# A change to a kernel

A Trainium2 kernel in raw Bass. Each change is traced through the code before it is run; then its result is given, and at the end why.

## The inputs

From the reference program:

~~~python
kernel_name = 'mk_perceiver_d1_seqx_r2_cd80c0'
~~~

The reference program's inputs, by name, type and shape:

~~~text
x: float32 [2, 128, 1024]
ctx_1024: float32 [2, 2048, 512]
mask_BxS2_bf1: bool [2, 2048]
L0_xattn_Wq: float32 [1024, 2048]
L0_xattn_Wk: float32 [512, 1024]
L0_xattn_Wv: float32 [512, 1024]
L0_xattn_Wo: float32 [2048, 1024]
L0_attn_mask: int32 [2, 1, 1024]
L0_attn_in_proj_w: float32 [8512, 1024]
L0_attn_conv_w: float32 [4352, 1, 4]
L0_attn_conv_b: float32 [4352]
L0_attn_A_log: float32 [64]
L0_attn_dt_bias: float32 [64]
L0_attn_D: float32 [64]
L0_attn_norm_w: float32 [4096]
L0_attn_out_proj_w: float32 [1024, 4096]
L0_ffn_gate_w: float32 [16, 1024]
L0_ffn_w1: float32 [16, 1408, 1024]
L0_ffn_w2: float32 [16, 1024, 704]
L0_ffn_shared_w1: float32 [2816, 1024]
L0_ffn_shared_w2: float32 [1024, 1408]
~~~

## The kernel

This version passes the check below. Parts that the changes do not touch are left out, as marked.

~~~python
from contextlib import ExitStack
import concourse.bass as bass
from concourse import mybir
ALU = mybir.AluOpType
ACT = mybir.ActivationFunctionType
AX = mybir.AxisListType
F32 = mybir.dt.float32
F32R = mybir.dt.float32r
U8 = mybir.dt.uint8
P = 128
BATCH, SEQ, DM = 2, 128, 1024
KD = DM // P
TOK = BATCH * SEQ
CTX, DC = 2048, 512
KC = DC // P
HD = 128
# ... lines 17 to 19 left out
LOWEST = -3.0e38
INTER, NST, SSM_H, HP = 4096, 128, 64, 64
XB = INTER // P
EXPERTS, TOPK, EI = 16, 6, 704
# ... lines 24 to 30 stand in the diff
        self.eng, self.sem, self.base, self.n = eng, sem, base, 0
    def link(self, ins):
        self.n += 1
        ins.then_inc(self.sem, 1)
        self.eng.wait_ge(self.sem, self.base + self.n)
# ... lines 36 to 39 left out
def split3(pe, out, pairs, first, last):
    n = len(pairs)
    for i, ((sh, sl), (mh, ml)) in enumerate(pairs):
        pe.matmul(out, sh, mh, start=first and i == 0, stop=False)
# ... lines 44 to 50 stand in the diff
        @block.sync
        def _(sp):
            if load_x is not None:
                for b in range(BATCH):
                    sp.dma_start(t.x_res[:, b, :], load_x[b]).then_inc(x_in, 16)
        @block.vector
        def _(dve):
            c = Chain(dve, chain, 5 * round_)
            if load_x is not None:
                dve.wait_ge(x_in, 16 * BATCH)
            c.link(dve.memset(t.eps[:, :], EPS))
            for b in range(BATCH):
                for h in range(2):
                    ins = dve.bn_stats(t.stats[:, b, h, :], t.x_res[:, b, h * HALF:(h + 1) * HALF])
                c.link(ins)
                dve.bn_aggr(t.meanvar[:, b, :], t.stats[:, b, :, :]).then_inc(var_ready, 1)
# ... lines 67 to 73 stand in the diff
                    n = 2 * b + g
                    dve.wait_ge(hi_written, four + n + 1)
                    bank = t.bank[n][:, :].rearrange("p (k s) -> p k s", k=4)
                    at = (slice(None), slice(4 * g, 4 * g + 4), slice(b * SEQ, (b + 1) * SEQ))
                    dve.tensor_tensor(t.xn_lo[at], bank, t.xn_hi[at].bitcast(F32),
                                      ALU.subtract).then_inc(lo_written, 1)
        @block.scalar
        def _(act):
# ... lines 82 to 85 left out
            for b in range(BATCH):
                for g in range(2):
                    n = 2 * b + g
                    act.wait_ge(turned, four + n + 1)
                    bank = t.bank[n][:, :].rearrange("p (k s) -> p k s", k=4)
                    act.activation(t.xn_hi[:, 4 * g:4 * g + 4, b * SEQ:(b + 1) * SEQ], bank,
                                   ACT.Copy).then_inc(hi_written, 1)
        @block.tensor
        def _(pe):
            for b in range(BATCH):
                pe.wait_ge(xn_ready, two + b + 1)
                for g in range(2):
# ... lines 98 to 101 left out
                    mm.then_inc(turned, 1)
def attention_block(nc, sem, ctx_in, mask, Wq, Wk, Wv, Wo, t, a):
    LOOP = KVH - 1
    ctx_loaded = [sem("ctx_loaded0"), sem("ctx_loaded1")]
    ctx_turned, ctx_hi, ctx_lo = (sem(f"ctx_{x}") for x in ("turned", "hi", "lo"))
# ... lines 107 to 114 left out
        sem(x) for x in ("scores_filled", "scores_read", "negmax_ready", "exp_done"))
# ... lines 116 to 120 left out
    S = [t.bank[3], t.bank[4]]
    J = [t.bank[5], t.bank[6]]
    PTB = [S[0], S[1], J[1]]
    R = t.bank[7]
# ... lines 125 to 128 left out
    with nc.Block() as block:
        @block.sync
        def _(sp):
            def load_kv(n, g):
                sp.wait_ge(kv_lo, n + 1)
                for i, w in enumerate((Wk, Wv)):
                    src = w.rearrange("(k p) n -> p k n", p=P)[:, :, bass.ds(g * HD, HD)]
                    sp.dma_start(a.kv_nat[:, i, :, :], src).then_inc(kv_loaded, 16)
            def load_wq(n, g, first=False):
# ... lines 138 to 140 left out
                src = Wq.rearrange("(k p) n -> p k n", p=P)[:, :, bass.ds(g * 2 * HD, 2 * HD)]
                sp.dma_start(a.w_nat[:, :].rearrange("p (k n) -> p k n", k=KD), src).then_inc(wq_loaded, 16)
            def load_wo(n, g, last=False):
# ... lines 144 to 147 left out
                src = Wo.rearrange("(m p) n -> p m n", p=P)[:, bass.ds(g * 2, 2), :]
                sp.dma_start(a.w_nat[:, :].rearrange("p (j n) -> p j n", j=2), src).then_inc(wo_loaded, 16)
            for b in range(BATCH):
# ... lines 151 to 154 left out
                for i in range(SB // 2):
# ... lines 156 to 160 left out
                    dst = a.w_nat[:, (i % 2) * DM:(i % 2 + 1) * DM].rearrange("p (r c) -> p r c", r=2)
                    src = ctx_in[b, i * 2 * P:(i + 1) * 2 * P, :].rearrange("(r p) c -> p r c", p=P)
                    sp.dma_start(dst, src).then_inc(ctx_loaded[i % 2], 16)
# ... lines 164 to 172 left out
        def _(pool):
            def lo_of(lo, nat, hi, sem_done):
                pool.tensor_tensor(lo, nat, hi.bitcast(F32), ALU.subtract).then_inc(sem_done, 1)
# ... lines 176 to 184 left out
            pool.sem_inc(kv_lo, 1)
            pool.sem_inc(wq_lo, 1)
            pool.sem_inc(wo_lo, 2)
# ... lines 188 to 371 left out
        def _(pe):
# ... lines 373 to 434 left out
            def broadcast_inverse(n):
                pe.wait_ge(diag_ready, 2 * n + 2)
                pe.wait_ge(vt_lo, CH * n + CH)
                pe.matmul(R[:, 0:2 * SEQ], t.ones[:, :], a.diag[:, :], start=True, stop=True).then_inc(rb_filled, 1)
            def weigh_values(n):
# ... lines 440 to 448 left out
                def weigh(r):
                    pe.wait_ge(pt_lo, GR * n + r + 2)
                    pairs = [((a.v_hi[:, 2 * r + q, :], a.v_lo[:, 2 * r + q, :]),
                              (a.pt_hi[:, r % 3, q * 2 * SEQ:(q + 1) * 2 * SEQ],
                               a.pt_lo[:, r % 3, q * 2 * SEQ:(q + 1) * 2 * SEQ])) for q in range(2)]
                    return split3(pe, PVB[:, 0:2 * SEQ], pairs, r == 0, r == GR - 1)
# ... lines 455 to 475 left out
            pe.sem_inc(out_filled, 1)
            pe.sem_inc(v_filled, 1)
            pe.sem_inc(vt_filled, 2)
            for b in range(BATCH):
# ... lines 480 to 484 left out
                for i in range(SB):
# ... lines 486 to 492 left out
                    half = a.w_nat[:, (i // 2 % 2) * DM + (i % 2) * DC:(i // 2 % 2) * DM + (i % 2 + 1) * DC]
# ... lines 494 to 511 left out
T_CREDIT, LO_CREDIT = 12, 2
class Turn:
    def __init__(self, sem, t, f, name, slots):
        self.t, self.f = t, f
        self.turned, self.hi, self.lo = sem(name + "_turned"), sem(name + "_hi"), sem(name + "_lo")
        self.loaded = [[sem(f"{name}_loaded{w}_{s}") for s in range(slots)] for w in range(3)]
    def tensor(self, pe, m, w, s, loaded):
        pe.wait_ge(self.loaded[w][s], loaded)
        for half in range(2):
            pe.wait_ge(self.lo, 6 * m + (2 * w + half + 1))
            for r in range(4):
                mm = pe.transpose(self.t.bank[4 + half][:, r * P:(r + 1) * P],
                                  self.f.nat[:, s, w, (4 * half + r) * P:(4 * half + r + 1) * P],
                                  self.t.ident[:, :])
            mm.then_inc(self.turned, 1)
    def scalar(self, act, m, w, s):
        for half in range(2):
            act.wait_ge(self.turned, 6 * m + (2 * w + half + 1 + T_CREDIT))
            act.activation(self.f.w_hi[:, s, w, half * HALF:(half + 1) * HALF],
                           self.t.bank[4 + half][:, :], ACT.Copy).then_inc(self.hi, 1)
    def vector(self, dve, m, w, s):
        for half in range(2):
            at = (slice(None), s, w, slice(half * HALF, (half + 1) * HALF))
            dve.wait_ge(self.hi, 6 * m + (2 * w + half + 1))
            dve.tensor_tensor(self.f.w_lo[at], self.t.bank[4 + half][:, :],
                              self.f.w_hi[at].bitcast(F32), ALU.subtract).then_inc(self.lo, 1)
    def stage_free(self, sp, m):
# ... lines 539 to 561 stand in the diff
    turned, hi_w, lo_w = sem("head_turned"), sem("head_hi"), sem("head_lo")
    projected, copied, conved, tanhed, bc_ready = (sem(f"head_{x}") for x in ("proj", "copied", "conved", "tanhed", "bc"))
    g_filled, zdt_ready, exp_dt, w_ready, ln_dt, a_ready, padded, m_zeroed = (
        sem(f"head_{x}") for x in ("g", "zdt", "expdt", "w", "lndt", "a", "padded", "mzero"))
    chain, dtT_ready = sem("head_chain"), sem("head_dtT")
    BANKS = [0, 1, 2, 3, 4]
    with nc.Block() as block:
        @block.sync
        def _(sp):
            r0 = 2 * INTER
            for w, (r, n) in enumerate(((r0, P), (r0 + P, P), (r0 + 2 * P, SSM_H))):
                sp.dma_start(nat[0:n, 0, w, :], in_proj[r:r + n, :]).then_inc(tiles[w], 16)
# ... lines 574 to 576 left out
            for j in range(2):
                src = bc(D.rearrange("(a i two) -> a two i", a=1, two=2)[:, j, :], 0, HP)
                sp.dma_start(m.dcol[j * HP:(j + 1) * HP, :], src, allow_slow_non_contiguous=True).then_inc(consts, 16)
# ... lines 580 to 588 left out
        def _(act):
            for q in range(5):
                act.wait_ge(turned, q + 1)
                w, half = q // 2, q % 2
                act.activation(wh[:, 0, w, half * HALF:(half + 1) * HALF], t.bank[q][:, :],
                               ACT.Copy).then_inc(hi_w, 1)
            act.wait_ge(padded, 1)
            for n in range(2):
# ... lines 597 to 599 left out
                act.activation(m.xpad[:, :, 3:3 + SEQ], t.bank[5 + n][:, 0:TOK].rearrange("p (b s) -> p b s", b=BATCH),
                               ACT.Copy).then_inc(copied, 1)
# ... lines 602 to 611 left out
            act.activation(m.a_hi[:, :, :], m.a[:, :, :], ACT.Copy).then_inc(ln_dt, 1)
        @block.vector
        def _(dve):
            c = Chain(dve, chain)
            for q in range(5):
                dve.wait_ge(hi_w, q + 1)
                w, half = q // 2, q % 2
                at = (slice(None), 0, w, slice(half * HALF, (half + 1) * HALF))
                dve.tensor_tensor(wl[at], t.bank[q][:, :], wh[at].bitcast(F32), ALU.subtract).then_inc(lo_w, 1)
# ... lines 621 to 623 left out
            for n in range(2):
# ... lines 625 to 629 left out
                dve.scalar_tensor_tensor(m.bc[:, n, :], m.th[:, :], 1.0, m.z[:, :], ALU.add,
                                         ALU.mult).then_inc(bc_ready, 1)
# ... lines 632 to 634 left out
            dve.scalar_tensor_tensor(m.nabs[:, :, :], m.zdt[:, :, :], -1.0, m.zdt[:, :, :], ALU.mult, ALU.min).then_inc(zdt_ready, 1)
# ... lines 636 to 650 left out
            dve.scalar_tensor_tensor(m.a[:, :, :], m.zdt[:, :, :], -1.0,
                                     bc(m.ea[:, :].rearrange("p (a h) -> p a h", a=1), 1, BATCH),
                                     ALU.mult, ALU.mult).then_inc(a_ready, 1)
# ... lines 654 to 662 left out
        def _(pe):
            for w in range(3):
                n = SSM_H if w == 2 else P
                pe.wait_ge(tiles[w], 16)
                for half in range(1 if w == 2 else 2):
# ... lines 668 to 672 left out
                    mm.then_inc(turned, 1)
            for w in range(2):
                pe.wait_ge(lo_w, 2 * w + 2)
                ks = [slice(k * P, (k + 1) * P) for k in range(KD)]
# ... lines 677 to 694 left out
def conv(dve, c, m, i, done):
    z = m.z[:, :].rearrange("p (b s) -> p b s", b=BATCH)
    def col(k):
        return m.convw[:, bass.ds(i, 1), k:k + 1].rearrange("p a k -> p (a k)")
    c.link(dve.tensor_scalar(z, m.xpad[:, :, 0:SEQ], col(0), m.convb[:, bass.ds(i, 1)], ALU.mult, ALU.add))
    for k in range(1, 4):
        ins = dve.scalar_tensor_tensor(z, m.xpad[:, :, k:k + SEQ], col(k), z, ALU.mult, ALU.add)
# ... lines 702 to 705 left out
def mixer_block(nc, sem, in_proj, out_proj, t, m):
    T = Turn(sem, t, m, "mix", 2)
    XBK, GBK = t.bank[6], t.bank[7]
    x_filled, x_copied, conved, tanh_x, xs_ready = (sem("mix_" + x) for x in ("x", "xcopied", "conved", "tanhx", "xs"))
    xt_filled, xdt_ready, atri_ready, s_filled, exp_done, m_ready = (
        sem("mix_" + x) for x in ("xt", "xdt", "atri", "s", "exp", "m"))
    gate_filled, tanh_g, sg_ready, y_filled, y_ready, ynw_ready, sq_done = (
        sem("mix_" + x) for x in ("gate", "tanhg", "sg", "y", "yready", "ynw", "sq"))
    yn_hi, yn_lo, mixed, sum_filled, var_ready, std_ready, rstd_ready = (
# ... lines 715 to 718 left out
    with nc.Block() as block:
        @block.sync
        def _(sp):
            def load(i, s):
# ... lines 723 to 725 left out
                src = out_proj.rearrange("(h p) i -> p h i", p=P)[:, :, bass.ds(i * P, P)]
# ... lines 727 to 731 left out
        def _(pool):
            def scan_weights(i):
                tri = bc(bc(t.tri[:, :].rearrange("p (x y l) -> p x y l", x=1, y=1), 1, BATCH), 2, 2)
                for dst, src in ((m.atri_hi, m.a_hi[:, :, :].bitcast(F32)), (m.atri_lo, m.a_lo[:, :, :])):
                    col = bc(src[:, :, bass.ds(i * 2, 2)].rearrange("p b (j l) -> p b j l", l=1), 3, SEQ)
                    ins = pool.tensor_tensor(dst[:, :].rearrange("p (b j l) -> p b j l", b=BATCH, j=2), tri, col, ALU.mult)
                ins.then_inc(atri_ready, 1)
            def step(i, last=False):
# ... lines 740 to 742 left out
                pool.tensor_tensor(m.mt[:, :].rearrange("p (b j l) -> p b j l", b=BATCH, j=2), ev, gm,
                                   ALU.mult).then_inc(m_ready, 1)
# ... lines 745 to 751 left out
            pool.sem_inc(sq_done, 1)
# ... lines 753 to 759 left out
        def _(act):
            def copy_x(i):
                act.wait_ge(x_filled, i + 1)
                act.wait_ge(conved, i + 1)
                act.activation(m.xpad[:, :, 3:3 + SEQ], XBK[:, 0:TOK].rearrange("p (b s) -> p b s", b=BATCH),
                               ACT.Copy).then_inc(x_copied, 1)
# ... lines 766 to 768 left out
            def step(i, u, last=False):
                act.wait_ge(s_filled, i + 1)
                act.activation(m.e[:, :], GBK[:, :], ACT.Exp).then_inc(exp_done, 1)
                if not last:
                    T.scalar(act, i + 1, 0, 1 - u)
                act.wait_ge(gate_filled, i + 1)
                act.activation(m.thg[:, :], GBK[:, 0:TOK], ACT.Tanh, scale=0.5).then_inc(tanh_g, 1)
# ... lines 776 to 778 left out
                act.activation(m.yn_hi[:, :], m.ynw[:, :], ACT.Copy).then_inc(yn_hi, 1)
# ... lines 780 to 795 left out
        def _(dve):
            def make_x(i):
                dve.wait_ge(tanh_x, i + 1)
                dve.scalar_tensor_tensor(m.xs[:, :], m.th[:, :], 1.0, m.z[:, :], ALU.add,
                                         ALU.mult).then_inc(xs_ready, 1)
# ... lines 801 to 803 left out
            def step(i, u, last=False):
                dve.wait_ge(xt_filled, i + 1)
                for j in range(2):
                    at = slice(j * HP, (j + 1) * HP)
                    ins = dve.tensor_tensor(
# ... lines 809 to 811 left out
                ins.then_inc(xdt_ready, 1)
# ... lines 813 to 816 left out
                dve.scalar_tensor_tensor(m.sg[:, :], m.thg[:, :], 1.0, GBK[:, 0:TOK], ALU.add,
                                         ALU.mult).then_inc(sg_ready, 1)
# ... lines 819 to 822 left out
                dve.scalar_tensor_tensor(m.ynw[:, :], m.y[:, :], m.normw[:, bass.ds(i, 1)], m.sg[:, :], ALU.mult,
                                         ALU.mult).then_inc(ynw_ready, 1)
                if not last:
                    T.vector(dve, i + 1, 1, 1 - u)
                dve.wait_ge(yn_hi, i + 1)
                dve.tensor_tensor(m.yn_lo[:, :], m.ynw[:, :], m.yn_hi[:, :].bitcast(F32),
                                  ALU.subtract).then_inc(yn_lo, 1)
# ... lines 830 to 833 left out
            dve.sem_inc(T.lo, LO_CREDIT)
            dve.sem_inc(conved, 1)
            dve.sem_inc(sg_ready, 1)
# ... lines 837 to 846 left out
            dve.tensor_scalar(m.var[:, :], XBK[:, 0:BATCH], 0.25 / INTER, None, ALU.mult).then_inc(var_ready, 1)
# ... lines 848 to 851 left out
            for b in range(BATCH):
                for h in range(2):
                    at = slice(h * HALF, (h + 1) * HALF)
                    dve.scalar_tensor_tensor(t.x_res[:, b, at], t.bank[2 * b + h][:, :], m.rstd[:, b:b + 1],
                                             t.x_res[:, b, at], ALU.mult, ALU.add)
        @block.tensor
# ... lines 858 to 864 stand in the diff
                pe.wait_ge(xs_ready, i + 1)
                for b in range(BATCH):
                    mm = pe.transpose(XBK[:, b * P:(b + 1) * P], m.xs[:, b * SEQ:(b + 1) * SEQ], t.ident[:, :])
# ... lines 868 to 870 left out
                pe.matmul(GBK[:, :], t.after[:, :], m.atri_hi[:, :], start=True, stop=False)
                pe.matmul(GBK[:, :], t.after[:, :], m.atri_lo[:, :], start=False, stop=True).then_inc(s_filled, 1)
                if not last:
# ... lines 874 to 880 stand in the diff
                    for j in range(2):
                        at = (2 * b + j) * SEQ
                        mm = pe.matmul(XBK[:, b * SEQ:(b + 1) * SEQ], m.xdt[:, b, j, :], m.mt[:, at:at + SEQ],
                                       start=j == 0, stop=j == 1)
                mm.then_inc(y_filled, 1)
                if not last:
                    T.tensor(pe, i + 1, 1, 1 - u, landed)
                    pe.wait_ge(y_ready, i + 1)
                    project_x(i + 1, 1 - u)
# ... lines 890 to 900 stand in the diff
            with pe.Fori(0, STEPS // W - 1) as r:
                for u in range(W):
                    step(r, u)
# ... lines 904 to 906 left out
            for b in range(BATCH):
                mm = pe.matmul(XBK[:, b:b + 1], m.sumsq[:, b * SEQ:(b + 1) * SEQ], t.ones[:, 0:1],
                               start=True, stop=True)
            mm.then_inc(sum_filled, 1)
def router_block(nc, sem, gate_w, t, r):
    loaded, turned, gw_hi, gw_lo = (sem("rt_" + x) for x in ("loaded", "turned", "hi", "lo"))
    logits_filled, max_ready, exp_done, comb_ready, comb_turned, combT_ready, spread, spread_read = (
# ... lines 914 to 940 stand in the diff
            act.activation(r.gw_hi[:, :], t.bank[0][:, 0:KD * EXPERTS], ACT.Copy).then_inc(gw_hi, 1)
            for b in range(BATCH):
                act.wait_ge(max_ready, 1)
# ... lines 944 to 946 left out
            act.activation(r.combT[:, :], t.bank[7][0:EXPERTS, 0:TOK], ACT.Copy).then_inc(combT_ready, 1)
            for n in range(TILES // 2):
                act.wait_ge(spread, n + 1)
                act.activation(r.comb[:, 2 * n:2 * n + 2, :], t.bank[n % 4 + 3][:, :].rearrange("p (a s) -> p a s", a=2),
                               ACT.Copy).then_inc(spread_read, 1)
        @block.vector
        def _(dve):
            c = Chain(dve, chain)
            dve.wait_ge(gw_hi, 1)
            dve.tensor_tensor(r.gw_lo[:, :], t.bank[0][:, 0:KD * EXPERTS], r.gw_hi[:, :].bitcast(F32),
                              ALU.subtract).then_inc(gw_lo, 1)
            dve.wait_ge(logits_filled, 1)
            dve.tensor_copy(r.logitT[:, :], t.bank[1][0:EXPERTS, 0:TOK]).then_inc(logitT_ready, 1)
# ... lines 960 to 962 left out
            dve.tensor_scalar(r.negmax[:, :], r.negmax[:, :], -1.0, None, ALU.mult).then_inc(max_ready, 1)
# ... lines 964 to 966 left out
            for b in range(BATCH):
                c.link(dve.tensor_scalar(r.prob[:, b, :], r.prob[:, b, :], r.psum[:, b:b + 1], None, ALU.mult))
                pj = bc(r.prob[:, b, :].rearrange("p (a j) -> p a j", a=1), 1, EXPERTS)
                pe_ = bc(r.prob[:, b, :].rearrange("p (e a) -> p e a", a=1), 2, EXPERTS)
                c.link(dve.tensor_tensor(r.eq[:, :, :], pj, pe_, ALU.is_equal))
                c.link(dve.tensor_tensor(r.eq[:, :, :], r.eq[:, :, :], r.ltri[:, :, :], ALU.mult))
                c.link(dve.tensor_tensor(r.gt[:, :, :], pj, pe_, ALU.is_gt))
                c.link(dve.tensor_tensor(r.gt[:, :, :], r.gt[:, :, :], r.eq[:, :, :], ALU.add))
                c.link(dve.tensor_reduce(r.rank[:, :], r.gt[:, :, :], AX.X, ALU.add))
                dve.scalar_tensor_tensor(r.weight[:, b, :], r.rank[:, :], TOPK - 0.5, r.prob[:, b, :], ALU.is_lt,
# ... lines 977 to 983 stand in the diff
            mm.then_inc(turned, 1)
            pe.wait_ge(gw_lo, 1)
            out = t.bank[1][0:EXPERTS, 0:TOK]
            for k in range(KD):
                es = slice(k * EXPERTS, (k + 1) * EXPERTS)
                pe.matmul(out, r.gw_hi[:, es], t.xn_hi[:, k, :], start=k == 0, stop=False)
                pe.matmul(out, r.gw_hi[:, es], t.xn_lo[:, k, :], start=False, stop=False)
# ... lines 991 to 994 left out
            for b in range(BATCH):
                mm = pe.transpose(t.bank[2][:, b * EXPERTS:(b + 1) * EXPERTS], r.logitT[:, b * SEQ:(b + 1) * SEQ],
                                  t.ident[0:EXPERTS, 0:EXPERTS])
            mm.then_inc(logits_filled, 1)
            for b in range(BATCH):
                pe.wait_ge(comb_ready, b + 1)
# ... lines 1001 to 1007 stand in the diff
                for v in range(2):
                    mm = pe.matmul(t.bank[n % 4 + 3][:, v * TOK:(v + 1) * TOK], r.sel[:, 2 * n + v, :],
# ... lines 1010 to 1125 stand in the diff
                for h in range(2):
                    at = slice(h * HALF, (h + 1) * HALF)
                    dve.tensor_tensor(t.x_res[:, b, at], t.bank[2 * b + h][:, :], t.x_res[:, b, at],
                                      ALU.add).then_inc(y_ready, 1)
# ... lines 1130 to 1166 stand in the diff
            pair(SHARED, last=True)
class Tensors:
    pass
def program(nc, x, ctx_1024, mask, Wq, Wk, Wv, Wo, in_proj_w, conv_w, conv_b, A_log, dt_bias, D, norm_w,
            out_proj_w, gate_w, w1, w2, shared_w1, shared_w2, out):
    with ExitStack() as whole:
        def sem(name):
            return whole.enter_context(nc.semaphore(name))
        def maker(stack, prefix):
            def sb(name, shape, dt=F32):
                return stack.enter_context(nc.sbuf_tensor(prefix + name, shape, dt))
            return sb
        t = Tensors()
        sb = maker(whole, "t_")
        t.x_res = sb("x_res", [P, BATCH, DM])
        t.xn_hi = sb("xn_hi", [P, KD, TOK], F32R)
        t.xn_lo = sb("xn_lo", [P, KD, TOK], F32R)
# ... lines 1184 to 1186 left out
        t.after = sb("after", [P, P], F32R)
        t.zeros = sb("zeros", [P, P], F32R)
        t.eps = sb("eps", [P, 1])
        t.stats = sb("stats", [P, BATCH, 2, 6])
        t.meanvar = sb("meanvar", [P, BATCH, 2])
        t.std = sb("std", [P, BATCH])
        t.rstd = sb("rstd", [P, BATCH])
        t.bank = [whole.enter_context(nc.psum_tensor(f"bank{n}", [P, HALF], F32)) for n in range(8)]
        made = sem("masks_made")
        with nc.sbuf_tensor("after_f", [P, P], F32) as after_f, nc.Block() as block:
            @block.gpsimd
            def _(pool):
# ... lines 1199 to 1202 left out
                pool.memset(t.zeros[:, :].bitcast(F32), 0.0).then_inc(made, 1)
                pool.wait_ge(made, 5)
                pool.affine_select(out=t.ident[:, :], in_=t.ident[:, :], compare_op=ALU.not_equal, fill=1.0, base=0,
                                   pattern=[[-1, P]], channel_multiplier=1)
                pool.affine_select(out=t.tri[:, :], in_=t.tri[:, :], compare_op=ALU.is_ge, fill=0.0, base=0,
                                   pattern=[[1, P]], channel_multiplier=-1)
                pool.affine_select(out=after_f[:, :], in_=after_f[:, :], compare_op=ALU.is_gt, fill=0.0, base=0,
                                   pattern=[[-1, P]], channel_multiplier=1).then_inc(made, 1)
                pool.wait_ge(made, 6)
                pool.tensor_copy(t.after[:, :], after_f[:, :])
# ... lines 1213 to 1219 stand in the diff
        layernorm(load_x=x)
        with ExitStack() as stack:
            a = Tensors()
            sb = maker(stack, "a_")
# ... lines 1224 to 1236 left out
            a.w_hi = sb("w_hi", [P, 2 * DM], F32R)
            a.w_lo = sb("w_lo", [P, 2 * DM], F32R)
# ... lines 1239 to 1257 left out
        with ExitStack() as stack:
            m = Tensors()
            sb = maker(stack, "m_")
            m.nat = sb("nat", [P, 2, 3, DM])
            m.w_hi = sb("w_hi", [P, 2, 3, DM], F32R)
            m.w_lo = sb("w_lo", [P, 2, 3, DM], F32R)
# ... lines 1264 to 1279 left out
            m.a_lo = sb("a_lo", [P, BATCH, SSM_H])
            m.a_hi = sb("a_hi", [P, BATCH, SSM_H], F32R)
# ... lines 1282 to 1286 left out
            m.sg = sb("sg", [P, TOK])
# ... lines 1288 to 1298 left out
            m.mt = sb("mt", [P, HALF])
            m.yn_hi = sb("yn_hi", [P, TOK], F32R)
            m.yn_lo = sb("yn_lo", [P, TOK], F32R)
            m.var = sb("var", [P, BATCH])
            m.std = sb("std", [P, BATCH])
            m.rstd = sb("rstd", [P, BATCH])
            mixer_head_block(nc, sem, in_proj_w, conv_w, conv_b, A_log, dt_bias, D, norm_w, t, m)
# ... lines 1306 to 1312 stand in the diff
                sb = maker(inner, "r_")
                r.gw = sb("gw", [EXPERTS, DM])
                r.gw_hi = sb("gw_hi", [P, KD * EXPERTS], F32R)
                r.gw_lo = sb("gw_lo", [P, KD * EXPERTS], F32R)
                r.logit = sb("logit", [P, BATCH, EXPERTS])
                r.prob = sb("prob", [P, BATCH, EXPERTS])
                r.weight = sb("weight", [P, BATCH, EXPERTS])
                r.negmax = sb("negmax", [P, BATCH])
                r.psum = sb("psum", [P, BATCH])
                r.ltri = sb("ltri", [P, EXPERTS, EXPERTS])
                r.eq = sb("eq", [P, EXPERTS, EXPERTS])
# ... lines 1324 to 1341 stand in the diff
_INS = ["x", "ctx_1024", "mask_BxS2_bf1", "L0_xattn_Wq", "L0_xattn_Wk", "L0_xattn_Wv", "L0_xattn_Wo",
        "L0_attn_in_proj_w", "L0_attn_conv_w", "L0_attn_conv_b", "L0_attn_A_log", "L0_attn_dt_bias", "L0_attn_D",
        "L0_attn_norm_w", "L0_attn_out_proj_w", "L0_ffn_gate_w", "L0_ffn_w1", "L0_ffn_w2", "L0_ffn_shared_w1",
        "L0_ffn_shared_w2"]
# ... lines 1346 to 1361 left out
~~~

## The check

Each version is built for the chip and then run in the instruction-level simulator with its race detector on. The run must end, and the outputs must be finite and agree with the reference within bounds. A version can fail by a data race, a semaphore race, a deadlock, NaN or inf, wrong values, a read of memory that it has not written, or a refusal by the build. The simulator fills memory that was never written with NaN and refuses most reads of bytes that still belong to an earlier tile. The race detector takes semaphore waits and drains, with what follows from them, as order. Queue order serves between TensorE's matmuls and transposes, except in the row-tile case below; on another engine it does not order a compute instruction's write after an earlier compute instruction's read, whatever the distance. It also counts as data races, when nothing orders them, two engines on one PSUM bank and 32-partition quadrant, reads included; two matmuls from different row tiles of one tiling mode into one bank and quadrant; and two Pool instructions in which different Q7 cores both read or both write the same 16 partitions, the cores being counted from each operand's start partition. A wait on an engine's compute instruction covers its earlier compute instructions. Most reads of SBUF or PSUM bytes last written under another tensor's name are refused, padding included.

## Change 1, to the kernel above

~~~diff
--- before.py
+++ after.py
@@ -24,7 +24,10 @@
 PAIR = 2 * EI
 JB = PAIR // P
 PAIRS = EXPERTS // 2
+Q = 32
+QW = PAIR // 4
 EPS = 1e-5
+QUAD_ROUNDS = (2,)
 HALF = 512
 class Chain:
     def __init__(self, eng, sem, base=0):
@@ -44,7 +47,11 @@
         pe.matmul(out, sh, ml, start=False, stop=False)
         mm = pe.matmul(out, sl, mh, start=False, stop=last and i == n - 1)
     return mm
-def layernorm_block(nc, sems, round_, t, load_x=None):
+def by_quad(row):
+    return row.rearrange("p (a k h) -> p a k h", a=4, k=KD)
+def blocks_by_quad(row):
+    return row.rearrange("p (k a h) -> p a k h", a=4, k=KD)
+def layernorm_block(nc, sems, round_, t, quads, load_x=None):
     x_in, chain, var_ready, std_ready, xn_ready, turned, hi_written, lo_written = sems
     two, four = 2 * round_, 4 * round_
     with nc.Block() as block:
@@ -67,7 +74,8 @@
             for b in range(BATCH):
                 dve.wait_ge(std_ready, two + b + 1)
                 c.link(dve.reciprocal(t.rstd[:, b:b + 1], t.std[:, b:b + 1]))
-                dve.tensor_scalar(t.xn[:, b, :], t.x_res[:, b, :], t.meanvar[:, b, 0:1],
+                rows, to = (by_quad(t.x_res[:, b, :]), blocks_by_quad(t.xn[:, b, :])) if quads else (t.x_res[:, b, :], t.xn[:, b, :])
+                dve.tensor_scalar(to, rows, t.meanvar[:, b, 0:1],
                                   t.rstd[:, b:b + 1], ALU.subtract, ALU.mult).then_inc(xn_ready, 1)
             for b in range(BATCH):
                 for g in range(2):
@@ -539,23 +547,21 @@
         sp.wait_ge(self.turned, 6 * m + 6)
     def ready(self, pe, m, w):
         pe.wait_ge(self.lo, 6 * m + (2 * w + 2 + LO_CREDIT))
-    def project(self, pe, out, w, s):
-        f, t = self.f, self.t
-        ks = [slice(k * P, (k + 1) * P) for k in range(KD)]
-        return split3(pe, out, [((f.w_hi[:, s, w, ks[k]], f.w_lo[:, s, w, ks[k]]),
-                                 (t.xn_hi[:, k, :], t.xn_lo[:, k, :])) for k in range(KD)], True, True)
-    def accumulate(self, pe, hi, lo, s, last):
-        for b in range(BATCH):
-            rows = slice(b * SEQ, (b + 1) * SEQ)
-            for h in range(2):
-                at = slice(h * HALF, (h + 1) * HALF)
-                mm = split3(pe, self.t.bank[2 * b + h][:, :],
-                            [((hi[:, rows], lo[:, rows]), (self.f.w_hi[:, s, 2, at], self.f.w_lo[:, s, 2, at]))],
-                            False, last)
-        return mm
-    def zero_sums(self, pe):
-        for n in range(4):
-            pe.matmul(self.t.bank[n][:, :], self.t.zeros[:, :], self.t.xn_hi[:, 0:2, :], start=True, stop=False)
+def project(pe, t, f, out, w, s):
+    ks = [slice(k * P, (k + 1) * P) for k in range(KD)]
+    return split3(pe, out, [((f.w_hi[:, s, w, ks[k]], f.w_lo[:, s, w, ks[k]]),
+                             (t.xn_hi[:, k, :], t.xn_lo[:, k, :])) for k in range(KD)], True, True)
+def accumulate(pe, t, f, hi, lo, s, last):
+    for b in range(BATCH):
+        rows = slice(b * SEQ, (b + 1) * SEQ)
+        for h in range(2):
+            at = slice(h * HALF, (h + 1) * HALF)
+            mm = split3(pe, t.bank[2 * b + h][:, :],
+                        [((hi[:, rows], lo[:, rows]), (f.w_hi[:, s, 2, at], f.w_lo[:, s, 2, at]))], False, last)
+    return mm
+def zero_sums(pe, t):
+    for n in range(4):
+        pe.matmul(t.bank[n][:, :], t.zeros[:, :], t.xn_hi[:, 0:2, :], start=True, stop=False)
 def mixer_head_block(nc, sem, in_proj, conv_w, conv_b, A_log, dt_bias, D, norm_w, t, m):
     nat, wh, wl = m.nat, m.w_hi, m.w_lo
     tiles, consts = [sem(f"head_tile{w}") for w in range(3)], sem("head_consts")
@@ -858,7 +864,7 @@
         def _(pe):
             def project_x(i, s):
                 T.ready(pe, i, 0)
-                T.project(pe, XBK[:, 0:TOK], 0, s).then_inc(x_filled, 1)
+                project(pe, t, m, XBK[:, 0:TOK], 0, s).then_inc(x_filled, 1)
             def step(r, u, last=False):
                 i = r * W + u
                 landed = 16 * r + 16 * (1 + u)
@@ -874,7 +880,7 @@
                     T.tensor(pe, i + 1, 0, 1 - u, landed)
                 T.ready(pe, i, 1)
                 pe.wait_ge(exp_done, i + 1)
-                T.project(pe, GBK[:, 0:TOK], 1, u).then_inc(gate_filled, 1)
+                project(pe, t, m, GBK[:, 0:TOK], 1, u).then_inc(gate_filled, 1)
                 pe.wait_ge(xdt_ready, i + 1)
                 pe.wait_ge(m_ready, i + 1)
                 for b in range(BATCH):
@@ -890,11 +896,11 @@
                     T.tensor(pe, i + 1, 2, 1 - u, landed)
                 T.ready(pe, i, 2)
                 pe.wait_ge(yn_lo, i + 1)
-                mm = T.accumulate(pe, m.yn_hi, m.yn_lo, u, last)
+                mm = accumulate(pe, t, m, m.yn_hi, m.yn_lo, u, last)
                 if last:
                     mm.then_inc(mixed, 1)
             pe.sem_inc(T.turned, T_CREDIT)
-            T.zero_sums(pe)
+            zero_sums(pe, t)
             for w in range(3):
                 T.tensor(pe, 0, w, 0, 16)
             project_x(0, 0)
@@ -914,27 +920,24 @@
         sem("rt_" + x) for x in ("logits", "max", "exp", "comb", "cturned", "cT", "spread", "sread"))
     logitT_ready = sem("rt_logitT")
     sel_steps, ltri_ready, chain = sem("rt_sel"), sem("rt_ltri"), sem("rt_chain")
-    TILES = 3 * PAIRS
+    TILES = PAIRS
     with nc.Block() as block:
         @block.sync
         def _(sp):
-            sp.dma_start(r.gw[:, :], gate_w).then_inc(loaded, 16)
+            for a in range(4):
+                sp.dma_start(blocks_by_quad(r.gw[:, :])[:, a], by_quad(gate_w)[:, a]).then_inc(loaded, 16)
         @block.gpsimd
         def _(pool):
             pool.memset(r.sel[:, :, :], 0.0).then_inc(sel_steps, 1)
             pool.memset(r.ltri[:, :, :], 1.0).then_inc(sel_steps, 1)
-            pool.memset(r.comb[:, TILES:TILES + 3, :], 1.0).then_inc(sel_steps, 1)
+            pool.memset(r.comb[:, TILES:TILES + 1, :], 1.0).then_inc(sel_steps, 1)
             pool.wait_ge(sel_steps, 3)
             pool.affine_select(out=r.ltri[:, :, :], in_=r.ltri[:, :, :], compare_op=ALU.is_gt, fill=0.0, base=0,
                                pattern=[[1, EXPERTS], [-1, EXPERTS]], channel_multiplier=0).then_inc(ltri_ready, 1)
-            sel = r.sel[:, :, :].rearrange("e (q part) p -> e q part p", part=3)
-            for part in range(3):
-                for half in range(2):
-                    second = 1 if part + half >= 2 else 0
-                    view = sel[:, :, part, half * HP:(half + 1) * HP]
-                    ins = pool.affine_select(out=view, in_=view, compare_op=ALU.not_equal, fill=1.0, base=-second,
-                                             pattern=[[-2, PAIRS], [0, HP]], channel_multiplier=1)
-                    ins.then_inc(sel_steps, 1)
+            for half in range(2):
+                view = r.sel[:, :, half * HP:(half + 1) * HP]
+                pool.affine_select(out=view, in_=view, compare_op=ALU.not_equal, fill=1.0, base=-half,
+                                   pattern=[[-2, PAIRS], [0, HP]], channel_multiplier=1).then_inc(sel_steps, 1)
         @block.scalar
         def _(act):
             act.wait_ge(turned, 1)
@@ -977,7 +980,7 @@
                                          ALU.mult).then_inc(comb_ready, 1)
         @block.tensor
         def _(pe):
-            pe.wait_ge(loaded, 16)
+            pe.wait_ge(loaded, 64)
             for k in range(KD):
                 mm = pe.transpose(t.bank[0][:, k * EXPERTS:(k + 1) * EXPERTS], r.gw[:, k * P:(k + 1) * P],
                                   t.ident[0:EXPERTS, 0:EXPERTS])
@@ -1001,7 +1004,7 @@
                 mm = pe.transpose(t.bank[7][0:EXPERTS, b * SEQ:(b + 1) * SEQ], r.weight[:, b, :], t.ident[:, :])
             mm.then_inc(comb_turned, 1)
             pe.wait_ge(combT_ready, 1)
-            pe.wait_ge(sel_steps, 9)
+            pe.wait_ge(sel_steps, 5)
             for n in range(TILES // 2):
                 if n >= 4:
                     pe.wait_ge(spread_read, n - 3)
@@ -1010,116 +1013,176 @@
                                    r.combT[:, :], start=True, stop=True)
                 mm.then_inc(spread, 1)
 def ffn_block(nc, sem, w1, w2, sw1, sw2, out, t, f, comb):
-    T = Turn(sem, t, f, "ffn", 3)
+    turned, w_hi_done, lo_dve, lo_pool = (sem("ffn_" + x) for x in ("turned", "hi", "lo_dve", "lo_pool"))
+    rows_loaded = [sem(f"ffn_rows{s}") for s in range(3)]
+    cols_loaded = [sem(f"ffn_cols{c}") for c in range(3)]
     GBK, UBK = t.bank[6], t.bank[7]
     gate_filled, silu_done, sgc_ready, up_filled, act_ready, act_hi, act_lo, summed, y_ready, stored = (
         sem("ffn_" + x) for x in ("gate", "silu", "sgc", "up", "act", "acthi", "actlo", "summed", "y", "stored"))
     cw_ready = sem("ffn_cw")
     SHARED = PAIRS
+    CREDIT = 6
     def slot(j):
-        return j % 3
-    def landed(q, j):
-        return 64 * q + 16 * (j // 3 + 1 + (j in (5, 8)))
-    def shared_landed(j):
-        return 64 * SHARED + 16 * (j // 3 + 1)
+        return j % JB % 3
+    def uses(s):
+        return len([j for j in range(JB) if slot(j) == s])
+    def rows_landed(q, j):
+        q, j = q + j // JB, j % JB
+        return q * (64 * uses(slot(j))) + 64 * (j // 3 + 1)
     with nc.Block() as block:
         @block.sync
         def _(sp):
-            w1f = w1.rearrange("e o h -> (e o) h")
-            w2f = w2.rearrange("e (b p) i -> p e b i", p=P)
-            def load_pair(q):
+            def load_rows(step, j, src):
+                sp.wait_ge(turned, 3 * step + 2)
+                for a in range(4):
+                    sp.dma_start(f.nat[a * Q:(a + 1) * Q, slot(j), :, :], src(a)).then_inc(rows_loaded[slot(j)], 16)
+            def load_cols(c, src):
+                n = min(4, JB - 4 * c) * Q
+                for a in range(4):
+                    sp.dma_start(f.nat_c[a * Q:(a + 1) * Q, c, :, 0:n], src(a, 4 * c * Q, n)).then_inc(cols_loaded[c], 16)
+            def rows_of(q, j):
+                def src(a):
+                    return w1.rearrange("e (s o) h -> o (e s) h", s=4)[
+                        j * Q:(j + 1) * Q, bass.ds(q * 8, 8), a * 2 * P:(a + 1) * 2 * P]
+                return src
+            def cols_of(q):
+                def src(a, col, n):
+                    at = a % 2 * QW + col
+                    return w2.rearrange("e (b p) i -> p e b i", p=Q)[
+                        :, bass.ds(q * 2 + a // 2, 1), :, at:at + n].rearrange("p e b i -> p (e b) i")
+                return src
+            def shared_rows(j):
+                def src(a):
+                    return sw1.rearrange("(s o) h -> o s h", s=8)[j * Q:(j + 1) * Q, :, a * 2 * P:(a + 1) * 2 * P]
+                return src
+            def shared_cols(a, col, n):
+                return sw2.rearrange("(b p) i -> p b i", p=Q)[:, :, a * QW + col:a * QW + col + n]
+            def pair(q, rows, cols, next_cols):
                 for j in range(JB):
-                    step = q * JB + j
-                    T.stage_free(sp, step)
-                    for w in range(2):
-                        row = j * P + w * EI
-                        if j == 5:
-                            sp.dma_start(f.nat[0:HP, slot(j), w, :],
-                                         w1f[bass.ds(q * 4 * EI + row, HP), :]).then_inc(T.loaded[w][slot(j)], 16)
-                            sp.dma_start(f.nat[HP:P, slot(j), w, :],
-                                         w1f[bass.ds(q * 4 * EI + 2 * EI + w * EI, HP), :]).then_inc(T.loaded[w][slot(j)], 16)
-                        else:
-                            if j > 5:
-                                row += EI
-                            sp.dma_start(f.nat[:, slot(j), w, :],
-                                         w1f[bass.ds(q * 4 * EI + row, P), :]).then_inc(T.loaded[w][slot(j)], 16)
-                    dst = f.nat[:, slot(j), 2, :].rearrange("p (b i) -> p b i", b=KD)
-                    pieces = {5: ((0, 5 * P, 0, HP), (1, 0, HP, HP))}.get(j, ((j > 5, j * P - (j > 5) * EI, 0, P),))
-                    for e, col, at, n in pieces:
-                        src = w2f[:, bass.ds(q * 2 + int(e), 1), :, col:col + n].rearrange("p e b i -> p (e b) i")
-                        sp.dma_start(dst[:, :, at:at + n], src).then_inc(T.loaded[2][slot(j)], 16)
-            with sp.Fori(0, PAIRS) as q:
-                load_pair(q)
-            for j in range(JB):
-                T.stage_free(sp, SHARED * JB + j)
-                for w in range(2):
-                    row = j * P + w * PAIR
-                    sp.dma_start(f.nat[:, slot(j), w, :], sw1[row:row + P, :]).then_inc(T.loaded[w][slot(j)], 16)
-                sp.dma_start(f.nat[:, slot(j), 2, :].rearrange("p (b i) -> p b i", b=KD),
-                             sw2.rearrange("(b p) i -> p b i", p=P)[:, :, j * P:(j + 1) * P]).then_inc(T.loaded[2][slot(j)], 16)
+                    load_rows(q * JB + j, j, rows(j))
+                    if j == 0:
+                        load_cols(1, cols)
+                    elif j == 4:
+                        load_cols(2, cols)
+                    elif j == 8 and next_cols is not None:
+                        load_cols(0, next_cols)
+            load_cols(0, cols_of(0))
+            with sp.Fori(0, PAIRS - 1) as q:
+                pair(q, lambda j: rows_of(q, j), cols_of(q), cols_of(q + 1))
+            pair(PAIRS - 1, lambda j: rows_of(PAIRS - 1, j), cols_of(PAIRS - 1), shared_cols)
+            pair(SHARED, shared_rows, shared_cols, None)
             for b in range(BATCH):
                 sp.wait_ge(y_ready, 2 * b + 2)
                 sp.dma_start(out[b], t.x_res[:, b, :]).then_inc(stored, 16)
             sp.wait_ge(stored, 16 * BATCH)
         @block.gpsimd
         def _(pool):
-            def weigh(q, j):
-                step = q * JB + j
-                pool.wait_ge(silu_done, step + 2)
-                pool.wait_ge(act_ready, step + 1)
-                part = 0 if j < 5 else 1 if j == 5 else 2
-                pool.tensor_tensor(f.sgc[:, :], f.sg[:, :], f.cw[:, part, :], ALU.mult).then_inc(sgc_ready, 1)
-            with pool.Fori(0, PAIRS + 1) as q:
-                pool.tensor_copy(f.cw[:, :, :], comb[:, bass.ds(q * 3, 3), :]).then_inc(cw_ready, 1)
+            def split_up(step, s):
+                pool.wait_ge(w_hi_done, 3 * step + 2)
+                pool.tensor_tensor(f.w_lo[:, s, 1, :], f.wt[:, 1, :], f.w_hi[:, s, 1, :].bitcast(F32),
+                                   ALU.subtract).then_inc(lo_pool, 1)
+            def pair(q, last=False):
+                pool.tensor_copy(f.cw[:, :], comb[:, bass.ds(q, 1), :].rearrange("p a s -> p (a s)")).then_inc(cw_ready, 1)
                 pool.wait_ge(cw_ready, q + 1)
                 for j in range(JB):
-                    weigh(q, j)
+                    step = q * JB + j
+                    pool.wait_ge(silu_done, step + 2)
+                    pool.wait_ge(act_ready, step + 1)
+                    pool.tensor_tensor(f.sgc[:, :], f.sg[:, :], f.cw[:, :], ALU.mult).then_inc(sgc_ready, 1)
+                    if not (last and j == JB - 1):
+                        split_up(step + 1, slot(j + 1))
                 pool.wait_ge(sgc_ready, q * JB + JB)
+            pool.sem_inc(lo_pool, 1)
+            split_up(0, 0)
+            with pool.Fori(0, PAIRS) as q:
+                pair(q)
+            pair(SHARED, last=True)
         @block.scalar
         def _(act):
+            def hi(step, w, s):
+                act.wait_ge(turned, 3 * step + (w + 1 + CREDIT))
+                act.activation(f.w_hi[:, s, w, :], f.wt[:, w, :], ACT.Copy).then_inc(w_hi_done, 1)
+            def silu(step):
+                act.wait_ge(gate_filled, step + 1)
+                act.wait_ge(sgc_ready, step + 1)
+                act.activation(f.sg[:, :], GBK[:, 0:TOK], ACT.Silu).then_inc(silu_done, 1)
             def pair(q, last=False):
                 for j in range(JB):
-                    step, end = q * JB + j, last and j == JB - 1
-                    nxt = slot((j + 1) % JB)
-                    act.wait_ge(gate_filled, step + 1)
-                    act.activation(f.sg[:, :], GBK[:, 0:TOK], ACT.Silu).then_inc(silu_done, 1)
-                    if not end:
-                        T.scalar(act, step + 1, 0, nxt)
-                        T.scalar(act, step + 1, 1, nxt)
+                    step, left = q * JB + j, JB - 1 - j if last else JB
+                    if left:
+                        hi(step + 1, 1, slot(j + 1))
                     act.wait_ge(act_ready, step + 2)
                     act.activation(f.a_hi[:, :], f.a[:, :], ACT.Copy).then_inc(act_hi, 1)
-                    if not end:
-                        T.scalar(act, step + 1, 2, nxt)
+                    if left:
+                        hi(step + 1, 2, slot(j + 1))
+                        silu(step + 1)
+                    if left > 1:
+                        hi(step + 2, 0, slot(j + 2))
             act.sem_inc(silu_done, 1)
+            act.sem_inc(sgc_ready, 1)
             for w in range(3):
-                T.scalar(act, 0, w, 0)
+                hi(0, w, 0)
+            silu(0)
+            hi(1, 0, 1)
             with act.Fori(0, PAIRS) as q:
                 pair(q)
             pair(SHARED, last=True)
         @block.vector
         def _(dve):
-            def pair(q, last=False):
+            def turn_rows(q, j, w, shared=False):
+                step = q * JB + j
+                if w == 0:
+                    dve.wait_ge(lo_dve, 2 * step + 1)
+                else:
+                    dve.wait_ge(lo_pool, step + 1)
+                if w == 0:
+                    dve.wait_ge(rows_loaded[slot(j)], rows_landed(q, j))
+                for e in range(2):
+                    at = 4 * w + 2 * e if shared else 4 * e + 2 * w
+                    ins = dve.transpose(
+                        f.wt[:, w, :].rearrange("p (k b o) -> p b k o", k=KD, b=4)[:, 2 * e:2 * e + 2],
+                        f.nat[:, slot(j), at:at + 2, :].rearrange("p c (k h) -> p c k h", k=KD))
+                ins.then_inc(turned, 1)
+            def turn_cols(q, j):
+                c, jj = j % JB // 4, j % JB % 4
+                dve.wait_ge(lo_dve, 2 * (q * JB + j) + 2)
+                dve.wait_ge(cols_loaded[c], (q + j // JB) * 64 + 64)
+                dve.transpose(f.wt[:, 2, :].rearrange("p (b h) -> p b h", h=Q),
+                              f.nat_c[:, c, :, jj * Q:(jj + 1) * Q]).then_inc(turned, 1)
+            def lo(step, w, s):
+                dve.wait_ge(w_hi_done, 3 * step + (w + 1))
+                dve.tensor_tensor(f.w_lo[:, s, w, :], f.wt[:, w, :], f.w_hi[:, s, w, :].bitcast(F32),
+                                  ALU.subtract).then_inc(lo_dve, 1)
+            def pair(q, last=False, before_last=False):
                 for j in range(JB):
-                    step, end = q * JB + j, last and j == JB - 1
-                    nxt = slot((j + 1) % JB)
-                    if not end:
-                        T.vector(dve, step + 1, 0, nxt)
+                    step, left = q * JB + j, JB - 1 - j if last else JB
+                    if left:
+                        lo(step + 1, 0, slot(j + 1))
+                        turn_rows(q, j + 1, 1, last or before_last and j + 1 >= JB)
                     dve.wait_ge(up_filled, step + 1)
-                    dve.wait_ge(sgc_ready, step + 1)
+                    dve.wait_ge(sgc_ready, step + 2)
                     dve.tensor_tensor(f.a[:, :], UBK[:, 0:TOK], f.sgc[:, :], ALU.mult).then_inc(act_ready, 1)
-                    if not end:
-                        T.vector(dve, step + 1, 1, nxt)
+                    if left:
+                        turn_cols(q, j + 1)
                     dve.wait_ge(act_hi, step + 1)
                     dve.tensor_tensor(f.a_lo[:, :], f.a[:, :], f.a_hi[:, :].bitcast(F32),
                                       ALU.subtract).then_inc(act_lo, 1)
-                    if not end:
-                        T.vector(dve, step + 1, 2, nxt)
-            dve.sem_inc(T.lo, LO_CREDIT)
+                    if left > 1:
+                        turn_rows(q, j + 2, 0, last or before_last and j + 2 >= JB)
+                    if left:
+                        lo(step + 1, 2, slot(j + 1))
+            dve.sem_inc(turned, CREDIT)
+            dve.sem_inc(lo_dve, 2)
             dve.sem_inc(act_ready, 1)
-            for w in range(3):
-                T.vector(dve, 0, w, 0)
-            with dve.Fori(0, PAIRS) as q:
+            turn_rows(0, 0, 0)
+            turn_rows(0, 0, 1)
+            lo(0, 0, 0)
+            turn_cols(0, 0)
+            turn_rows(0, 1, 0)
+            lo(0, 2, 0)
+            with dve.Fori(0, PAIRS - 1) as q:
                 pair(q)
+            pair(PAIRS - 1, before_last=True)
             pair(SHARED, last=True)
             dve.wait_ge(summed, 1)
             for b in range(BATCH):
@@ -1130,37 +1193,23 @@
         @block.tensor
         def _(pe):
             def gate(step, s):
-                T.ready(pe, step, 0)
+                pe.wait_ge(lo_dve, 2 * step + 3)
                 pe.wait_ge(silu_done, step + 1)
-                T.project(pe, GBK[:, 0:TOK], 0, s).then_inc(gate_filled, 1)
+                project(pe, t, f, GBK[:, 0:TOK], 0, s).then_inc(gate_filled, 1)
             def pair(q, last=False):
                 for j in range(JB):
                     step, end = q * JB + j, last and j == JB - 1
-                    nxt = slot((j + 1) % JB)
-                    if last:
-                        arrived = shared_landed(j + 1)
-                    elif j == JB - 1:
-                        arrived = landed(q + 1, 0)
-                    else:
-                        arrived = landed(q, j + 1)
+                    pe.wait_ge(lo_pool, step + 2)
+                    pe.wait_ge(act_ready, step + 1)
+                    project(pe, t, f, UBK[:, 0:TOK], 1, slot(j)).then_inc(up_filled, 1)
                     if not end:
-                        T.tensor(pe, step + 1, 0, nxt, arrived)
-                    T.ready(pe, step, 1)
-                    pe.wait_ge(act_ready, step + 1)
-                    T.project(pe, UBK[:, 0:TOK], 1, slot(j)).then_inc(up_filled, 1)
-                    if not end:
-                        T.tensor(pe, step + 1, 1, nxt, arrived)
-                        gate(step + 1, nxt)
-                        T.tensor(pe, step + 1, 2, nxt, arrived)
-                    T.ready(pe, step, 2)
+                        gate(step + 1, slot(j + 1))
+                    pe.wait_ge(lo_dve, 2 * step + 4)
                     pe.wait_ge(act_lo, step + 1)
-                    mm = T.accumulate(pe, f.a_hi, f.a_lo, slot(j), end)
+                    mm = accumulate(pe, t, f, f.a_hi, f.a_lo, slot(j), end)
                     if end:
                         mm.then_inc(summed, 1)
-            pe.sem_inc(T.turned, T_CREDIT)
-            T.zero_sums(pe)
-            for w in range(3):
-                T.tensor(pe, 0, w, 0, landed(0, 0))
+            zero_sums(pe, t)
             gate(0, 0)
             with pe.Fori(0, PAIRS) as q:
                 pair(q)
@@ -1213,7 +1262,7 @@
         def layernorm(**kw):
             with ExitStack() as stack:
                 t.xn = stack.enter_context(nc.sbuf_tensor(f"ln{len(normed)}_xn", [P, BATCH, DM], F32))
-                layernorm_block(nc, ln_sems, len(normed), t, **kw)
+                layernorm_block(nc, ln_sems, len(normed), t, len(normed) in QUAD_ROUNDS, **kw)
             normed.append(1)
         normed = []
         ln_sems = [sem("ln_" + x) for x in ("x_in", "chain", "var", "std", "xn", "turned", "hi", "lo")]
@@ -1306,7 +1355,7 @@
             mixer_block(nc, sem, in_proj_w, out_proj_w, t, m)
         layernorm()
         with ExitStack() as stack:
-            comb = stack.enter_context(nc.sbuf_tensor("comb", [P, 3 * PAIRS + 3, TOK], F32))
+            comb = stack.enter_context(nc.sbuf_tensor("comb", [P, PAIRS + 1, TOK], F32))
             with ExitStack() as inner:
                 r = Tensors()
                 r.comb = comb
@@ -1324,18 +1373,20 @@
                 r.gt = sb("gt", [P, EXPERTS, EXPERTS])
                 r.logitT = sb("logitT", [EXPERTS, TOK])
                 r.rank = sb("rank", [P, EXPERTS])
-                r.sel = sb("sel", [EXPERTS, 3 * PAIRS, P])
+                r.sel = sb("sel", [EXPERTS, PAIRS, P])
                 r.combT = sb("combT", [EXPERTS, TOK])
                 router_block(nc, sem, gate_w, t, r)
             f = Tensors()
             sb = maker(stack, "f_")
-            f.nat = sb("nat", [P, 3, 3, DM])
+            f.nat = sb("nat", [P, 3, 8, 2 * P])
+            f.nat_c = sb("nat_c", [P, 3, DM // Q, 4 * Q])
+            f.wt = sb("wt", [P, 3, DM])
             f.w_hi = sb("w_hi", [P, 3, 3, DM], F32R)
             f.w_lo = sb("w_lo", [P, 3, 3, DM], F32R)
             f.sg = sb("sg", [P, TOK])
             f.sgc = sb("sgc", [P, TOK])
             f.a = sb("a", [P, TOK])
-            f.cw = sb("cw", [P, 3, TOK])
+            f.cw = sb("cw", [P, TOK])
             f.a_hi = sb("a_hi", [P, TOK], F32R)
             f.a_lo = sb("a_lo", [P, TOK], F32R)
             ffn_block(nc, sem, w1, w2, shared_w1, shared_w2, out, t, f, comb)
~~~

### Trace

1. Hunks in order.
   - Constants Q=32, QW=352, QUAD_ROUNDS.
   - `by_quad`/`blocks_by_quad`, and `layernorm_block` writing `t.xn` permuted in round 2.
   - `project`, `accumulate`, `zero_sums` become plain functions; mixer call sites follow.
   - Router: TILES 24 to 8, `gate_w` in four DMAs, sel in two halves, waits 64 and 5.
   - ffn: weights turned by DVE into `f.wt`; semaphores `turned`, `w_hi_done`, `lo_dve`, `lo_pool`, `rows_loaded`, `cols_loaded`; `sgc_ready` gains a credit.
   - Tensors: `comb` [P,9,TOK], `nat`, `nat_c`, `wt`, `cw` [P,TOK].

2. Layernorm layout. Does the permutation agree with the weights? `to[a,k,h]` is column k*128+a*32+h, holding x column a*256+k*32+h. Once transposed, chunk k has partition a*32+h. `load_rows` puts columns a*256..a*256+255 on partitions a*32.., and the 32x32 transpose over `(k h)` puts h on the partition and k outermost in `wt`. They agree. The router's `gw` uses the same two views.

3. Router. `sel_steps` gets 3 memsets and 2 selects, 5, as awaited. Four DMAs of 16 make 64. `comb[:, 8:9]` is memset and rows 0..7 are filled by n=0..3, all nine before ffn reads them. Banks 3..6 hold the spreads. Nothing is wrong here.

4. Moved helpers. `project(pe, t, m, ...)` and `accumulate(pe, t, m, ...)` keep the operands, only with `self` replaced. The old `T` in ffn is gone along with all its waits.

5. Weight indices. For w1, s=4 of 352 rows: s 0,1 gate and 2,3 up; `at = 4*e+2*w` takes them. Shared: s=8, `4*w+2*e`. Output block b=2e..2e+1 gives partitions b*32+o, so partitions 0..63 belong to the first expert, matching sel's halves. `cols_of` uses a//2 for the expert and a%2*352 for the column, the same order. Chunk 2 loads 96 columns and j=8..10 reads 96. Input and output of each transpose are [P,2,8,32] or [P,32,32], in SBUF, 32x32 blocks as the Trainium skill's Vector page allows.

6. `turned` counts. Credit 6; then (0,w0)=7, (0,w1)=8, (0,w2)=9, (1,w0)=10, and in iteration 0: 11, 12, 13. `hi(0,0)` waits 7, `hi(1,0)` waits 10, `hi(1,1)` waits 11. `load_rows(step)` waits 3*step+2, meaning step-2's row turns are done. At the wrap, step 11 takes slot 0, last used by step 9 = 11-2. That closes.

7. DMA semaphores. Slots are used 4, 4, 3 times a pair; step 11 (q=1, j=0) waits 256+64=320, exactly its fifth load. The next load of a slot is issued only after the turn that followed the wait. `cols_loaded` waits 64 per pair; chunk 1 is reloaded at j=0 after step 11q-2's turn, past its last use at j=7. Chunks 2 and 0 are reloaded later than their last uses too.

8. `wt` reuse. `turn_rows(..,0)` for step+2 waits 2*step+5, the value after lo(step+1,0): credit 2 plus 2*step+3. `turn_cols` for step+1 waits 2*step+4, after lo(step,2). The w=1 turn waits `lo_pool` step+1, credit 1 plus splits 0..step-1. Each lo waited for its hi, so the ScalarE reader is covered.

9. `w_hi`/`w_lo` reuse at distance 2. `hi(step+1,2)` follows `act_ready >= step+2`, which needs up(step), which PE issued after accumulate(step-1). `hi(step+1,1)` follows act_ready step+1, hence up(step-1). `hi(step+2,0)` follows silu(step+1), hence gate(step). The lo writers wait on those hi. Ordered.

10. Deadlock. up(step) needs split_up(step), issued by Pool in its previous step. gate(step+1) needs lo(step+1,0), issued by DVE before its wait on up. `hi(step+1,2)` needs `turn_cols`, issued before DVE waits for `act_hi`. No cycle appears. In the last pair, left=1 at j=9 skips only step+2 work, consistently on DVE and ScalarE.

11. `sgc_ready`. Is the new credit carried to every waiter? `act.sem_inc(sgc_ready, 1)` makes the value 1 plus finished multiplies. `silu(step)` waits step+1: multiplies up to step-1. DVE's wait was moved from step+1 to step+2. Pool's wait stands as it was: `pool.wait_ge(sgc_ready, q * JB + JB)`. For q=0 that is 11, met by the credit plus multiplies 0..9. Multiply 10 is no longer covered.

12. What that wait guards. Multiply 10 reads `f.cw[:, :]`; the next instruction on those bytes is the `pool.tensor_copy(f.cw[:, :], ...)` of q=1, a write after a read on Pool. Could something between order it? After multiply 10 Pool runs `split_up(11, 0)`, waiting `w_hi_done >= 35`, i.e. hi(11,1). ScalarE issues that in iteration 10 before its `act_ready` wait; its latest sgc wait was in silu(10), value 11, multiplies up to 9. hi(11,1) also needs turn_rows(11,1) on DVE, which precedes DVE's `sgc_ready >= 12`; that turn's `lo_pool >= 12` covers split_up(10), issued before multiply 10. So no chain reaches multiply 10's completion.

13. Does Pool's own order serve? The check says queue order on an engine other than TensorE does not order a compute instruction's write after an earlier compute instruction's read, whatever the distance. The Trainium skill's GPSIMD page likewise says consecutive Pool instructions are not a barrier between cores. Whatever `Fori` adds at its back edge is not printed, but the seam from q=7 to `pair(SHARED, last=True)` comes after the loop as well, with wait 88 met by credit plus multiplies 0..86, and multiply 87 uncovered.

14. Other credits. `act_ready` and `silu_done` keep theirs; `cw_ready >= q+1` orders the copy before its multiplies. Is the double-engine increment of `sgc_ready` a semaphore race? Multiply 0 needs `silu_done >= 2`, after silu(0) and ScalarE's credit, so silu(0)'s wait of 1 is met by the credit alone.

15. Space: `nat` 24, `nat_c` 48, `wt` 12, `w_hi`+`w_lo` 72, `comb` 9 and small tiles 6 KiB make 171; the `t` tensors add roughly 27, near 198 of about 208. It fits.

16. Weighing. Layout, counts and slots hold. One fault stands: the credit on `sgc_ready` makes Pool's end-of-pair wait one short, so the refill of `f.cw` is unordered with the last multiply's read. Nothing is met before it. The forecast is a data race on `f.cw`, at the first seam between pairs; values would probably come out right.

Verdict before the run: it fails with a data race (chance of passing: 8 in 100).

### Result

The version failed with a data race.

~~~text
RaceCondition: Single-core race (core 0)
WRITE(f_cw) without proper synchronization with prior op READ(f_cw) which is Pool instruction #287, but this WRITE is only synchronized with Pool instructions through #286.
Prior Instruction I-5227 :  PL TensorTensor wait:S[ffn_act]>=R[Pool_tmp_5212] out=[dt.float32@f_sgc_set:[[256, 128], [1, 256]]] in=[dt.float32@f_sg_set:[[256, 128], [1, 256]], dt.float32@f_cw_set:[[256, 128], [1, 256]]] op=AluOpType.mult  update:S[ffn_sgc]++1
Current Instruction I-5099 :  PL TensorCopy out=[dt.float32@f_cw_set:[[256, 128], [1, 256]]] in=[dt.float32@comb_set:R[Pool_tmp_5104][[2304, 128], [1, 256]]]  update:S[ffn_cw]++1
~~~

## Trying a fix

Steps 11 to 13 found this. Prior I-5227 is Pool #287, the multiply reading f_cw; current I-5099 is the TensorCopy refilling it, synchronized only through #286. The wait must also count ScalarE's credit: q * JB + JB + 1. The other printed waits on sgc_ready already do.

~~~diff
--- before.py
+++ after.py
@@ -1092,5 +1092,5 @@
                     if not (last and j == JB - 1):
                         split_up(step + 1, slot(j + 1))
-                pool.wait_ge(sgc_ready, q * JB + JB)
+                pool.wait_ge(sgc_ready, q * JB + JB + 1)
             pool.sem_inc(lo_pool, 1)
             split_up(0, 0)
~~~

At q=0 the wait becomes 12, the credit plus multiplies 0 to 10, so the refill follows the last read. At the shared pair it becomes 100, which 99 multiplies and the credit reach exactly. Nothing the awaited multiply needs is issued later by Pool, so no deadlock arises. Later increments come after the wait. The remaining risk is a fault in the reuse of f.wt or the weight slots that this race hid; their counts close when recounted. Chance of passing: 86 in 100.

The patched version passed the check.

The run confirms that waiting for one more increment closes the race; the check reports no second fault behind it. The added wait is real order on the completion, so the patch cures the fault for the check; it was not run on a chip. It gives up only the overlap of the refill with the pair's last multiply, and no part of the change. No other printed wait needs mending.

## Why change 1 failed

The rule that decides is the check's: on an engine other than TensorE, queue order does not order a compute instruction's write after an earlier compute instruction's read. Before the change `sgc_ready` carried no credit, so `q * JB + JB` counted all eleven multiplies of the pair and protected the refill.

The multiply and the copy both span all 128 partitions. By the Trainium skill's GPSIMD page each core serves its own 16 and goes on once its share is done, so each core overwrites only what it read itself.

On a chip. Only the checker objects to this; by the code and the pages no harm to the result on a chip follows (not run).

The trace in hindsight. Steps 11 to 13 decided it, and the recount agrees with them: 35 for `w_hi_done`, 12 for `lo_pool`, and 88 for the q=7 wait, which covers multiplies 0 to 86.

In step 13 the GPSIMD page adds nothing, since its warning concerns partitions that a different core wrote; the check's rule alone carries the step. The "roughly 27" in step 15 rests partly on left-out tensors, though the patched version did build and run.

The message bears on the doubt about `Fori`: the copy named as current has a lower instruction number than the multiply before it, which fits the loop's back edge and shows that it gave no order. It names no trip, but by step 12 the first seam is already unordered. The patched version raises the wait at the q=7 seam too, to 89.

To carry over. When a credit is added to a semaphore, recount every wait on it, including one at a loop's end on the incrementing engine that guards a buffer's refill.
